# A change to a kernel

A Trainium2 kernel in Tile for eight cores. Each change is traced through the code before it is run; then its result is given, and at the end why.

## The inputs

From the reference program:

~~~python
kernel_name = 'mk_prb_d1_jaxref_r8_c2dca7'
_drawn_inputs = setup_float32
def setup_float32(seed: int=0):
    np.random.seed(seed)
    _w = jnp.asarray
    def _L0_attn_setup():
        import math
        import jax, jax.numpy as jnp
        import numpy as np
        B, S, D, H = (1, 256, 256, 16)
        HD = D // H
        SCALE = HD ** (-0.5)
        EPS = 1e-05
        def _layernorm(y, w, b):
            mu = jnp.mean(y, -1, keepdims=True)
            var = jnp.mean((y - mu) ** 2, -1, keepdims=True)
            return (y - mu) * jax.lax.rsqrt(var + EPS) * w + b
        key = jax.random.key(0)
        ks = jax.random.split(key, 8)
        std = D ** (-0.5)
        return {'x': jax.random.normal(ks[0], (B, S, D), jnp.float32), 'wq': jax.random.normal(ks[1], (D, D), jnp.float32) * std, 'wk': jax.random.normal(ks[2], (D, D), jnp.float32) * std, 'wv': jax.random.normal(ks[3], (D, D), jnp.float32) * std, 'wg': jax.random.normal(ks[4], (D, D), jnp.float32) * std, 'wo': jax.random.normal(ks[5], (D, D), jnp.float32) * std, 'ln_w': jnp.ones((D,), jnp.float32), 'ln_b': jnp.zeros((D,), jnp.float32)}
    _L0_attn_in = _L0_attn_setup()
    def _L0_ffn_setup():
        import jax, jax.numpy as jnp
        import numpy as np
        B, S, H = (1, 64, 256)
        I = 192
        E = 32
        K = 4
        SCALE = 1.8
        key = jax.random.key(0)
        ks = jax.random.split(key, 9)
        init = lambda k, shape: jax.random.normal(k, shape, jnp.float32) * (1.0 / np.sqrt(shape[-1]))
        return {'x': jax.random.normal(ks[0], (B, S, H), jnp.float32), 'router_w': init(ks[1], (E, H)), 'router_b': jnp.zeros((E,), jnp.float32), 'gate_w': init(ks[2], (E, I, H)), 'up_w': init(ks[3], (E, I, H)), 'down_w': init(ks[4], (E, H, I)), 'shared_gate_w': init(ks[5], (I, H)), 'shared_up_w': init(ks[6], (I, H)), 'shared_down_w': init(ks[7], (H, I))}
    _L0_ffn_in = _L0_ffn_setup()
    _d = {'L0_attn_x': _L0_attn_in['x'], 'L0_attn_wq': _L0_attn_in['wq'], 'L0_attn_wk': _L0_attn_in['wk'], 'L0_attn_wv': _L0_attn_in['wv'], 'L0_attn_wg': _L0_attn_in['wg'], 'L0_attn_wo': _L0_attn_in['wo'], 'L0_attn_ln_w': _L0_attn_in['ln_w'], 'L0_attn_ln_b': _L0_attn_in['ln_b'], 'L0_ffn_router_w': _L0_ffn_in['router_w'], 'L0_ffn_router_b': _L0_ffn_in['router_b'], 'L0_ffn_gate_w': _L0_ffn_in['gate_w'], 'L0_ffn_up_w': _L0_ffn_in['up_w'], 'L0_ffn_down_w': _L0_ffn_in['down_w'], 'L0_ffn_shared_gate_w': _L0_ffn_in['shared_gate_w'], 'L0_ffn_shared_up_w': _L0_ffn_in['shared_up_w'], 'L0_ffn_shared_down_w': _L0_ffn_in['shared_down_w']}
    _x0 = _d['L0_attn_x']
    _d['L0_attn_x'] = jax.random.normal(jax.random.fold_in(jax.random.key(0), 1), (2, 512, 256), dtype=_x0.dtype)
    del _x0
    return _d
def setup_float32(seed=0):
    import zlib
    import numpy as np
    out = dict(_drawn_inputs(seed))
    spreads = {'L0_attn_ln_w': (1.0, 0.2), 'L0_attn_ln_b': (0.0, 0.1), 'L0_ffn_router_b': (0.0, 0.1)}
    factors = {}
    for name, (base, spread) in spreads.items():
        noise = np.random.default_rng([zlib.crc32(name.encode()), seed]).standard_normal(out[name].shape)
        drawn = base * np.exp(spread * noise) if base else spread * noise
        out[name] = jnp.asarray(drawn.astype(out[name].dtype))
    for name, factor in factors.items():
        out[name] = (out[name] * factor).astype(out[name].dtype)
    return out
def setup_inputs():
    return {k: jnp.asarray(v).astype(jnp.bfloat16) for k, v in setup_float32(0).items()}
~~~

## The kernel

This version passes the check below.

~~~python
import math
from contextlib import ExitStack
import numpy as np
import ml_dtypes
import concourse.bass as bass
from concourse import mybir
BF = mybir.dt.bfloat16
F32 = mybir.dt.float32
I32 = mybir.dt.int32
ACT = mybir.ActivationFunctionType
ALU = mybir.AluOpType
SH = ("core_a", "core_b", "hbm")
GROUP = [list(range(8))]
NE, CAP, EPS = 32, 32, 1e-5
ENG = {getattr(mybir.EngineType, n) for n in ("PE", "Activation", "DVE", "Pool", "SP")}
def input_shard_spec():
    return {
        "L0_ffn_gate_w": (SH, None, None),
        "L0_ffn_up_w": (SH, None, None),
        "L0_ffn_down_w": (SH, None, None),
    }
def _consts():
    p = np.arange(128)
    tri = (p[:, None] < p[None, :]).astype(np.float32)
    causal = (p[:, None] <= p[None, :]).astype(np.float32)
    ident = np.eye(128, dtype=np.float32)
    iota1 = np.broadcast_to(np.arange(CAP, dtype=np.float32) - 256.0, (128, CAP))
    blk = (p[:, None] // 16 == p[None, :] // 16).astype(np.float32)
    lin = np.linspace(np.float32(math.log(1 / 32)), np.float32(math.log(1 / 64)), 16)
    gam = 1.0 - np.exp(lin.astype(np.float64))
    t = np.arange(128)
    dq = np.zeros((128, 2, 128))
    dke = np.zeros((128, 2, 128))
    dko = np.zeros((128, 2, 128))
    for m in range(2):
        h = (m * 128 + p) // 16
        g = gam[h][:, None]
        dq[:, m] = g ** t[None, :] * 0.25
        dk = g ** (-t[None, :].astype(np.float64))
        ev = (h % 2 == 0)[:, None]
        dke[:, m] = dk * ev
        dko[:, m] = dk * (~ev)
    first = np.concatenate([tri - 256.0 * ident, iota1], 1)
    dv = gam[None, :] ** (128.0 - p[:, None])
    second = np.concatenate(
        [causal, blk, dq.reshape(128, 256), dke.reshape(128, 256), dko.reshape(128, 256), dv], 1
    )
    cf = np.zeros((8, 8, 16, 16, 16))
    for r in range(8):
        for i in range(r % 4):
            for d in range(16):
                cf[r, r // 4 * 4 + i, d, :, d] = gam ** (128.0 * (r % 4 - i - 1))
    bf = ml_dtypes.bfloat16
    return first.astype(bf), second.astype(bf), cf.reshape(8, 128, 256).astype(bf)
def kernel(tc, ins, outs):
    nc = tc.nc
    c1, c2, dwn = _consts()
    consts = [nc.inline_tensor(c, name=n) for c, n in ((c1, "kc_first"), (c2, "kc_second"), (dwn, "kc_prev"))]
    with (
        tc.sbuf_pool(name="sb", bufs=1) as sb,
        tc.psum_pool(name="pp", bufs=7) as pp,
        tc.psum_pool(name="pf", bufs=1) as pf,
        tc.manual_schedule(engines=ENG),
        ExitStack() as stack,
    ):
        _body(tc, nc, ins, outs, consts, sb, pp, pf, stack)
def _body(tc, nc, ins, outs, consts, sb, pp, pf, stack):
    x = ins["L0_attn_x"].rearrange("b s d -> (b s) d")
    out = outs[0].rearrange("b s d -> (b s) d")
    c1d, c2d, dwd = consts
    def T(shape, dt=BF, name=None):
        return sb.tile(shape, dt, name=name)
    def PS(dt=F32):
        return pp.tile([128, 512 if dt == F32 else 1024], dt, name="ps", tag="ps")
    def V(out, in0, in1, op):
        return nc.vector.tensor_tensor(out=out, in0=in0, in1=in1, op=op)
    mm, tp_ = nc.tensor.matmul, nc.tensor.transpose
    xs = T([128, 8, 256], name="xs")
    xr = x.rearrange("(n p) d -> p n d", p=128)
    rw = T([NE, 256], name="rw")
    bb = T([128, NE], name="bb")
    k1 = T([128, 128 + CAP], name="k1")
    gu = T([128, 2, 2, 768], name="gu")
    dA = T([128, 1024], name="dA")
    dB = T([128, 1024], name="dB")
    wg = T([128, 2, 256], name="wg")
    wo = T([128, 2, 256], name="wo")
    wn = T([128, 3, 2, 256], name="wn")
    def ldx(eng, a):
        eng.dma_start(out=xs[:, a:a + 2, :], in_=xr[:, a:a + 2, :])
    def ldw(eng, i, n):
        eng.dma_start(out=wn[:, i], in_=ins["L0_attn_" + n].rearrange("(b p) d -> p b d", p=128))
    epst = T([128, 1], F32, name="epst")
    nc.vector.memset(epst[:], EPS)
    nones = T([128, 128], name="nones")
    nc.vector.memset(nones[:], -1.0 / 256)
    fin = pf.tile([128, 256], F32, name="fin")
    def keep_warm(n):
        for _ in range(n):
            mm(fin[:, 0:128], lhsT=nones[:], rhs=nones[:], start=True, stop=True)
    keep_warm(2)
    pid_p = nc.tensor.partition_id()
    pid_v = nc.vector.partition_id()
    wA = T([128, 2, NE], name="wA")
    wB = T([128, 2, NE], F32, name="wB")
    wC = T([128, 2, NE], name="wC")
    wD = T([128, 2, NE], name="wD")
    warm = T([128, 1], F32, name="warm")
    k2 = T([128, 1040], name="k2")
    causal, blkm = k2[:, 0:128], k2[:, 128:256]
    dq, dke, dko, dv = k2[:, 256:512], k2[:, 512:768], k2[:, 768:1024], k2[:, 1024:1040]
    cf = T([128, 256], name="cf")
    sgn = T([96, 2, 2, 256], name="sgn")
    sdn = T([128, 2, 192], name="sdn")
    lnn = T([128, 2, 2], name="lnn")
    lnf = T([128, 2, 2], F32, name="lnf")
    tri, iota1 = k1[:, 0:128], k1[:, 128:128 + CAP]
    ldx(nc.sync, 0)
    ldx(nc.scalar, 2)
    nc.scalar.activation(out=warm[:], in_=epst[:], func=ACT.Silu)
    ldx(nc.sync, 4)
    ldx(nc.gpsimd, 6)
    nc.scalar.dma_start(out=rw[:], in_=ins["L0_ffn_router_w"][:, :])
    nc.sync.dma_start(out=k1[:], in_=c1d[:, :])
    nc.sync.dma_start(out=bb[:], in_=ins["L0_ffn_router_b"][:].partition_broadcast(128))
    ldw(nc.scalar, 0, "wq")
    tr = nc.sync.dma_start_transpose
    tr(out=gu[:, 1], in_=ins["L0_ffn_gate_w"].rearrange("e i h -> (e i) h"))
    tr(out=gu[:, 0], in_=ins["L0_ffn_up_w"].rearrange("e i h -> (e i) h"))
    dwr = ins["L0_ffn_down_w"].rearrange("e h i -> (e h) i")
    tr(out=dA[:].unsqueeze(1), in_=dwr[:, 0:128])
    tr(out=dB[:].unsqueeze(1), in_=dwr[:, 64:192])
    tr(out=wg[:], in_=ins["L0_attn_wg"][:, :])
    tr(out=wo[:], in_=ins["L0_attn_wo"][:, :])
    nc.sync.dma_start(out=sdn[:], in_=ins["L0_ffn_shared_down_w"].rearrange("(b p) i -> p b i", p=128))
    nc.sync.dma_start(out=lnn[:, 0], in_=ins["L0_attn_ln_w"].rearrange("(m p) -> p m", p=128), allow_slow_non_contiguous=True)
    nc.sync.dma_start(out=lnn[:, 1], in_=ins["L0_attn_ln_b"].rearrange("(m p) -> p m", p=128), allow_slow_non_contiguous=True)
    ones = T([128, 128], name="ones")
    nc.gpsimd.memset(ones[:], 1.0)
    ident = T([128, 128], name="ident")
    nc.gpsimd.affine_select(out=ident[:], in_=ones[:], pattern=[[-1, 128]], compare_op=ALU.is_equal, fill=0.0, base=0, channel_multiplier=1)
    ident = ident[:]
    nhalf = T([128, 4], F32, name="nhalf")
    nc.gpsimd.memset(nhalf[:], -0.5)
    ldw(nc.gpsimd, 1, "wk")
    ldw(nc.gpsimd, 2, "wv")
    nc.gpsimd.dma_start(out=sgn[:, 0], in_=ins["L0_ffn_shared_gate_w"].rearrange("(b p) d -> p b d", p=96))
    nc.gpsimd.dma_start(out=sgn[:, 1], in_=ins["L0_ffn_shared_up_w"].rearrange("(b p) d -> p b d", p=96))
    pid_g = nc.gpsimd.partition_id()
    hA = T([128, 4, 2, 128], name="hA")
    hB = T([128, 4, 2, 128], name="hB")
    nc.vector.memset(hB[0:64].rearrange("p e c s -> p (e c s)"), 0.0)
    xT = T([128, 2, 2, 512], name="xT")
    st = T([128, 8, 6], F32, name="st")
    mv = T([128, 8, 2], F32, name="mv")
    std = T([128, 8], F32, name="std")
    rstd = T([128, 8], F32, name="rstd")
    nmr = T([128, 8], F32, name="nmr")
    zs = T([128, 8, NE], F32, name="zs")
    m8 = T([128, 8, 8], F32, name="m8")
    mk = T([128, 8, NE], name="mk")
    disp = T([128, 8, 4, CAP], name="disp")
    xn = T([128, 8, 256], name="xn")
    poss = {}
    wqkv = T([128, 2, 768], name="wqkv")
    wq, wkv = wqkv[:, :, 0:256], wqkv[:, :, 256:768]
    lgs = {}
    rtb = {}
    def router_w_t0():
        rtb[1] = rt = PS(BF)
        for k in range(2):
            tp_(rt[:, k * NE:(k + 1) * NE], rw[:, k * 128:(k + 1) * 128], ident[0:NE, 0:NE])
    def router_w_t1():
        nc.vector.tensor_copy(wA[:].rearrange("p k e -> p (k e)"), rtb[1][:, 0:2 * NE])
    def router_w_b():
        wb = PS()
        for i in range(2):
            for k in range(2):
                mm(wb[:, i * NE:(i + 1) * NE], lhsT=nones[:], rhs=wA[:, k, :], start=k == 0, stop=k == 1)
        rtb[0] = wb
    def router_w_c():
        V(wB[:].rearrange("p k e -> p (k e)"), rtb[0][:, 0:2 * NE], wA[:].rearrange("p k e -> p (k e)"), ALU.add)
    def router_w_d():
        nc.scalar.copy(wC[:], wB[:])
    def router_w_e():
        V(wD[:], wB[:], wC[:], ALU.subtract)
    txs = {}
    def x_transpose(hf):
        tx = PS(BF)
        for k in range(2):
            for j in range(4):
                tp_(tx[:, (k * 4 + j) * 128:(k * 4 + j + 1) * 128], xs[:, hf * 4 + j, k * 128:(k + 1) * 128], ident)
        txs[hf] = tx
    def x_evac(hf):
        nc.scalar.copy(xT[:, hf].rearrange("p k t -> p (k t)"), txs[hf][:])
    def bn(j):
        nc.vector.bn_stats(out=st[:, j, :], in_=xs[:, j, :])
    def ag(j):
        nc.vector.bn_aggr(out=mv[:, j, :], in_=st[:, j, :])
    def rstdev(hf):
        j0 = hf * 4
        nc.vector.tensor_scalar(out=std[:, j0:j0 + 4], in0=mv[:, j0:j0 + 4, 1], scalar1=EPS, scalar2=None, op0=ALU.add)
        nc.gpsimd.tensor_tensor(out=rstd[:, j0:j0 + 4], in0=std[:, j0:j0 + 4], in1=nhalf[:], op=ALU.pow)
    def logits(hf):
        lg = PS()
        for j in range(4):
            for i, w in enumerate((wC, wD)):
                for k in range(2):
                    mm(lg[:, j * NE:(j + 1) * NE], lhsT=xT[:, hf, k, j * 128:(j + 1) * 128], rhs=w[:, k, :],
                       start=(i == 0 and k == 0), stop=(i == 1 and k == 1))
        lgs[hf] = lg
    def norm_coef(hf):
        j0 = hf * 4
        nc.vector.scalar_tensor_tensor(out=nmr[:, j0:j0 + 4], in0=mv[:, j0:j0 + 4, 0], scalar=-1.0, in1=rstd[:, j0:j0 + 4], op0=ALU.mult, op1=ALU.mult)
    def norm_act(j):
        nc.scalar.activation(out=xn[:, j, :], in_=xs[:, j, :], func=ACT.Identity, scale=rstd[:, j:j + 1], bias=nmr[:, j:j + 1])
    def norm_pool(j):
        nc.gpsimd.tensor_scalar(out=xn[:, j, :], in0=xs[:, j, :], scalar1=rstd[:, j:j + 1], scalar2=nmr[:, j:j + 1], op0=ALU.mult, op1=ALU.add)
    def zh(hf):
        return zs[:, hf * 4:hf * 4 + 4, :]
    def z_scale(hf):
        V(zh(hf), lgs[hf][:, 0:4 * NE].rearrange("p (j e) -> p j e", e=NE), rstd[:, hf * 4:hf * 4 + 4].unsqueeze(2).to_broadcast([128, 4, NE]), ALU.mult)
    def z_bias(hf):
        V(zh(hf), zh(hf), bb[:].unsqueeze(1).to_broadcast([128, 4, NE]), ALU.add)
    def z_max(hf):
        for j in range(hf * 4, hf * 4 + 4):
            nc.vector.max(out=m8[:, j, :], in_=zs[:, j, :])
    def z_mask(hf):
        V(mk[:, hf * 4:hf * 4 + 4], zh(hf), m8[:, hf * 4:hf * 4 + 4, 3:4].to_broadcast([128, 4, NE]), ALU.is_ge)
        positions(hf)
    def positions(hf):
        poss[hf] = PS()
        mm(poss[hf][:, 0:128], lhsT=tri, rhs=mk[:, hf * 4:hf * 4 + 4].rearrange("p j e -> p (j e)"), start=True, stop=True)
    def dispatch(hf, slots, cs=(0, 1)):
        j0 = hf * 4
        p3 = poss[hf][:, 0:128].rearrange("p (j e) -> p j e", e=NE)
        for c in cs:
            V(disp[:, j0 + 2 * c:j0 + 2 * c + 2],
              p3[:, 2 * c:2 * c + 2, bass.ds(pid_v * 4, 4)].unsqueeze(3).to_broadcast([128, 2, 4, CAP]),
              slots.unsqueeze(1).unsqueeze(1).to_broadcast([128, 2, 4, CAP]), ALU.is_equal)
    xTa = T([128, 2, 128], name="xTa")
    lo = T([128, NE], F32, name="lo")
    mo8 = T([128, 8], F32, name="mo8")
    pmo = T([128, NE], name="pmo")
    th = T([128, NE], F32, name="th")
    den = T([128, NE], F32, name="den")
    ex = T([128, NE], F32, name="ex")
    exm = T([128, NE], F32, name="exm")
    ssum = T([128, 1], F32, name="ssum")
    rsum = T([128, 1], F32, name="rsum")
    cmb = T([128, NE], name="cmb")
    po = T([128, 8, 8, 16], name="po")
    pw = T([128, 8, 8, 16], name="pw")
    pwT = T([128, 8, 128], name="pwT")
    def combine_a(pmp):
        nc.vector.tensor_copy(lo[:].unsqueeze(1), zs[:, bass.ds(pid_v, 1), :])
        nc.vector.tensor_copy(pmo[:], pmp[:, 0:NE])
        nc.vector.max(out=mo8[:], in_=lo[:])
        nc.vector.tensor_scalar(out=lo[:], in0=lo[:], scalar1=mo8[:, 0:1], scalar2=None, op0=ALU.subtract)
    def bc4(a, e):
        return a[:].rearrange("p (r e) -> p e r", e=4)[:, e].unsqueeze(1).unsqueeze(3).to_broadcast([128, 2, 8, 16])
    def combine_po(es, slots):
        io = slots.rearrange("p (ch a) -> p ch a", a=16).unsqueeze(2).to_broadcast([128, 2, 8, 16])
        for e in es:
            nc.vector.tensor_tensor(out=po[:, e * 2:e * 2 + 2], in0=bc4(pmo, e), in1=io, op=ALU.is_equal)
    def combine_pw(es):
        for e in es:
            nc.gpsimd.tensor_tensor(out=pw[:, e * 2:e * 2 + 2], in0=po[:, e * 2:e * 2 + 2], in1=bc4(cmb, e), op=ALU.mult)
    def combine_th():
        nc.scalar.activation(out=th[:], in_=lo[:], func=ACT.Tanh, scale=0.5)
    def combine_1():
        nc.vector.tensor_scalar(out=den[:], in0=th[:], scalar1=-1.0, scalar2=1.0, op0=ALU.mult, op1=ALU.add)
    def combine_2():
        nc.vector.reciprocal(den[:], den[:])
    def combine_3():
        nc.vector.scalar_tensor_tensor(out=ex[:], in0=th[:], scalar=1.0, in1=den[:], op0=ALU.add, op1=ALU.mult)
    def combine_4():
        nc.vector.scalar_tensor_tensor(out=exm[:], in0=pmo[:], scalar=0.0, in1=ex[:], op0=ALU.is_lt, op1=ALU.mult, accum_out=ssum[:])
    def combine_5():
        nc.vector.reciprocal(rsum[:], ssum[:])
    def combine_6():
        nc.vector.tensor_scalar(out=cmb[:], in0=exm[:], scalar1=rsum[:], scalar2=1.8, op0=ALU.mult, op1=ALU.mult)
    def combine_t(half):
        pt = PS(BF)
        for i in range(4):
            tp_(pt[:, i * 128:(i + 1) * 128], pw[:, half * 4 + i].rearrange("p r a -> p (r a)"), ident)
        nc.scalar.copy(pwT[:, half * 4:half * 4 + 4].rearrange("p b t -> p (b t)"), pt[:, 0:512])
    sgu = T([128, 2, 2, 2, 96], name="sgu")
    sd = T([96, 2, 256], name="sd")
    sA = T([96, 256], name="sA")
    hs = T([96, 256], name="hs")
    wts = {}
    def shared_w():
        wts[2] = wt = PS(BF)
        for k in range(2):
            for q in range(2):
                for i in range(2):
                    n = (k * 2 + q) * 2 + i
                    tp_(wt[:, n * 96:(n + 1) * 96], sgn[:, q, i, k * 128:(k + 1) * 128], ident[0:96, 0:96])
    def shared_w_copy():
        nc.scalar.copy(sgu[:].rearrange("p k q b i -> p (k q b i)"), wts[2][:, 0:768])
    def shared_d():
        wt = PS(BF)
        for i in range(2):
            for h in range(2):
                tp_(wt[0:96, (i * 2 + h) * 128:(i * 2 + h + 1) * 128], sdn[:, h, i * 96:(i + 1) * 96], ident)
        nc.scalar.copy(sd[:].rearrange("p b h -> p (b h)"), wt[0:96, 0:512])
    def shared_x():
        psg = PS()
        for q in range(2):
            for i in range(2):
                n = q * 2 + i
                for k in range(2):
                    mm(psg[0:96, n * 128:(n + 1) * 128], lhsT=sgu[:, k, q, i, :], rhs=xTa[:, k, :], start=k == 0, stop=k == 1)
        nc.scalar.activation(out=sA[:], in_=psg[0:96, 0:256], func=ACT.Silu)
        V(hs[:], sA[:], psg[0:96, 256:512], ALU.mult)
    ghi = T([128, 2, 4, 128], name="ghi")
    xg = T([128, 2, 4, 8, CAP], name="xg")
    def gather(hf, engines):
        for h in range(2):
            g = PS()
            for j in range(4):
                mm(g[:, j * 128:j * 128 + 128], lhsT=xn[:, hf * 4 + j, h * 128:(h + 1) * 128],
                   rhs=disp[:, hf * 4 + j].rearrange("p e c -> p (e c)"), start=True, stop=True)
            dst = xg[:, h, :, hf * 4:hf * 4 + 4, :].rearrange("p e j c -> p j e c")
            src = g[:].rearrange("p (j e c) -> p j e c", j=4, e=4)
            if engines[h] == "v":
                nc.vector.tensor_copy(dst, src)
            else:
                nc.scalar.copy(dst, src)
    qs = T([128, 256], name="qs")
    ke = T([128, 256], name="ke")
    ko = T([128, 256], name="ko")
    gT = T([128, 256], name="gT")
    kv = T([128, 512], name="kv")
    vo = kv[:, 256:512]
    kp = T([128, 256], name="kp")
    sst = T([16, 256], name="sst")
    rst = T([128, 256], name="rst")
    kk = T([128, 256], name="kk")
    au = T([128, 2, 512], name="au")
    ss = T([128, 2, 128], name="ss")
    at = T([128, 4, 4, 128], name="at")
    def att_qk():
        qk = PS()
        for q, w in enumerate((wq, wkv)):
            for m in range(2):
                for k in range(2):
                    mm(qk[:, q * 256 + m * 128:q * 256 + m * 128 + 128], lhsT=w[:, k, m * 128:(m + 1) * 128], rhs=xTa[:, k, :], start=k == 0, stop=k == 1)
        return qk
    def att_k(qk):
        nc.scalar.copy(kk[:], qk[:, 256:512])
        nc.gpsimd.tensor_tensor(out=ke[:], in0=kk[:], in1=dke, op=ALU.mult)
        nc.gpsimd.tensor_tensor(out=ko[:], in0=kk[:], in1=dko, op=ALU.mult)
    def att_qs(qk):
        V(qs[:], qk[:, 0:256], dq, ALU.mult)
    def att_g():
        pv = PS()
        for m in range(2):
            for k in range(2):
                mm(pv[:, m * 128:(m + 1) * 128], lhsT=wg[:, k, m * 128:(m + 1) * 128], rhs=xTa[:, k, :], start=k == 0, stop=k == 1)
        nc.scalar.activation(out=gT[:], in_=pv[:, 0:256], func=ACT.Silu)
    def att_kv():
        pk = PS()
        for k in range(2):
            mm(pk[:], lhsT=xTa[:, k, :], rhs=wkv[:, k, :], start=k == 0, stop=k == 1)
        nc.scalar.copy(kv[:], pk[:])
        nc.gpsimd.tensor_tensor(
            out=kp[:].rearrange("p (h d) -> p h d", d=16), in0=kv[:, 0:256].rearrange("p (h d) -> p h d", d=16),
            in1=dv.unsqueeze(2).to_broadcast([128, 16, 16]), op=ALU.mult,
        )
    def att_state_own():
        pS = PS()
        for h in range(16):
            c = slice(h * 16, h * 16 + 16)
            mm(pS[0:16, c], lhsT=kp[:, c], rhs=kv[:, 256 + h * 16:272 + h * 16], start=True, stop=True)
        nc.scalar.copy(sst[:], pS[0:16, 0:256])
        inc = cc.remote_dma_broadcast_einops(rst[:], sst[:], remote_sem=cc.sems[7], repeat="R p f -> S (R p) f")
        cc.wait_inc(cc.sems[7], inc, acquire=[rst[:]])
    def att_state():
        pS = PS()
        for m in range(2):
            c = slice(m * 128, (m + 1) * 128)
            mm(pS[:, c], lhsT=cf[:, c], rhs=rst[:, c], start=True, stop=True)
        V(ss[:], pS[:, 0:256].rearrange("p (m t) -> p m t", m=2), blkm.unsqueeze(1).to_broadcast([128, 2, 128]), ALU.mult)
    def att_score(b):
        sc = PS()
        for m in range(2):
            for par, kx in enumerate((ke, ko)):
                n = m * 2 + par
                mm(sc[:, n * 128:(n + 1) * 128], lhsT=kx[b * 32:(b + 1) * 32, m * 128:(m + 1) * 128],
                   rhs=qs[b * 32:(b + 1) * 32, m * 128:(m + 1) * 128], start=True, stop=True)
        cb = causal.unsqueeze(1).to_broadcast([128, 4, 128])
        if b < 2:
            V(at[:, b], sc[:].rearrange("p (n t) -> p n t", n=4), cb, ALU.mult)
        else:
            nc.scalar.copy(au[:, b - 2], sc[:])
            nc.gpsimd.tensor_tensor(out=at[:, b], in0=au[:, b - 2].rearrange("p (n t) -> p n t", n=4), in1=cb, op=ALU.mult)
    yst = T([128, 2, 6], F32, name="yst")
    ymv = T([128, 2], F32, name="ymv")
    yv = T([128, 1], F32, name="yv")
    yr = T([128, 1], F32, name="yr")
    yn = T([128, 256], name="yn")
    zT = T([128, 256], name="zT")
    gw = T([128, 256], name="gw")
    gb = T([128, 256], name="gb")
    def att_gate_w():
        nc.gpsimd.tensor_tensor(
            out=gw[:].rearrange("p (m t) -> p m t", m=2), in0=gT[:].rearrange("p (m t) -> p m t", m=2),
            in1=lnf[:, 0].unsqueeze(2).to_broadcast([128, 2, 128]), op=ALU.mult,
        )
    def att_gate_b():
        for m in range(2):
            c = slice(m * 128, (m + 1) * 128)
            nc.scalar.activation(out=gb[:, c], in_=gT[:, c], func=ACT.Copy, scale=lnf[:, 1, m:m + 1])
    def att_out_a():
        y = PS()
        for m in range(2):
            mm(y[:, m * 128:(m + 1) * 128], lhsT=qs[:, m * 128:(m + 1) * 128], rhs=ss[:, m, :], start=True, stop=False)
            for hh in range(8):
                h = m * 8 + hh
                mm(y[:, h * 16:(h + 1) * 16], lhsT=at[:, hh // 2, m * 2 + hh % 2, :], rhs=vo[:, h * 16:(h + 1) * 16], start=False, stop=hh == 7)
        nc.vector.bn_stats(out=yst[:, 0, :], in_=y[:, 0:256])
        nc.vector.bn_aggr(out=ymv[:], in_=yst[:, 0, :])
        nc.vector.tensor_scalar(out=yn[:], in0=y[:, 0:256], scalar1=ymv[:, 0:1], scalar2=None, op0=ALU.subtract)
        nc.vector.tensor_scalar(out=yv[:], in0=ymv[:, 1:2], scalar1=EPS, scalar2=None, op0=ALU.add)
        nc.gpsimd.tensor_tensor(out=yr[:], in0=yv[:], in1=nhalf[:, 0:1], op=ALU.pow)
    def att_out_b():
        ty = PS(BF)
        for m in range(2):
            tp_(ty[:, m * 128:(m + 1) * 128], yn[:, m * 128:(m + 1) * 128], ident)
        V(zT[:], ty[:, 0:256], gw[:], ALU.mult)
    def w_transpose(k):
        wts[k] = wt = PS(BF)
        for i in range(6):
            tp_(wt[:, i * 128:(i + 1) * 128], wn[:, i // 2, i % 2, k * 128:(k + 1) * 128], ident)
    def w_copy(k):
        nc.scalar.copy(wqkv[:, k, :], wts[k][:, 0:768])
    keep_warm(12)
    x_transpose(0)
    router_w_t0()
    keep_warm(6)
    for j in (0, 1):
        bn(j)
    ag(0)
    ag(1)
    bn(2)
    bn(3)
    ag(2)
    ag(3)
    rstdev(0)
    router_w_t1()
    router_w_b()
    x_transpose(1)
    bn(4)
    router_w_c()
    x_evac(0)
    router_w_d()
    x_evac(1)
    nc.gpsimd.dma_start(out=k2[:], in_=c2d[:, :])
    bn(5)
    router_w_e()
    norm_coef(0)
    norm_pool(0)
    bn(6)
    bn(7)
    for j in (4, 5, 6, 7):
        ag(j)
    rstdev(1)
    keep_warm(4)
    norm_act(1)
    norm_act(3)
    logits(0)
    logits(1)
    w_transpose(0)
    w_copy(0)
    shared_w()
    w_transpose(1)
    z_scale(0)
    z_bias(0)
    z_max(0)
    z_scale(1)
    norm_coef(1)
    norm_act(7)
    shared_w_copy()
    w_copy(1)
    z_mask(0)
    z_bias(1)
    norm_pool(2)
    norm_pool(4)
    norm_pool(5)
    norm_pool(6)
    z_max(1)
    keep_warm(8)
    dispatch(0, iota1, (0,))
    z_mask(1)
    dispatch(0, iota1, (1,))
    pmp = PS()
    mm(pmp[:, 0:NE], lhsT=tri, rhs=mk[:, bass.ds(pid_p, 1), :].rearrange("p j e -> p (j e)"), start=True, stop=True)
    for q in (1, 0):
        nc.gpsimd.tensor_copy(ghi[:, :, :, q * 64:(q + 1) * 64], gu[:, q].rearrange("p k (e i) -> p k e i", e=4)[:, :, :, 128:192])
    nc.gpsimd.dma_start(out=cf[:].unsqueeze(1), in_=dwd[bass.ds(pid_g, 1), :, :].rearrange("c p f -> p c f"))
    dispatch(1, iota1)
    gather(0, "aa")
    tp = PS(BF)
    for k in range(2):
        tp_(tp[:, k * 128:(k + 1) * 128], xn[:, bass.ds(pid_p, 1), k * 128:(k + 1) * 128], ident)
    nc.vector.tensor_copy(xTa[:].rearrange("p k t -> p (k t)"), tp[:, 0:256])
    gather(1, "va")
    combine_a(pmp)
    qk = att_qk()
    att_k(qk)
    combine_th()
    recv = T([128, 8, 256], name="recv")
    og = T([128, 8, 256], name="og")
    more = [T([128, 8, 256], name=f"recv{r}") for r in range(1, 4)]
    ys = T([128, 8, 256], name="ys")
    s1 = T([128, 4, 512], name="s1")
    def gateup(e, between=()):
        rhs = [xg[:, k, e].rearrange("p j c -> p (j c)") for k in range(2)]
        pga = PS()
        pup = PS()
        for k in range(2):
            mm(pga[:, 0:256], lhsT=gu[:, 1, k, e * 192:e * 192 + 128], rhs=rhs[k], start=k == 0, stop=k == 1)
        for k in range(2):
            mm(pga[:, 256:512], lhsT=ghi[:, k, e, :], rhs=rhs[k], start=k == 0, stop=k == 1)
        for k in range(2):
            mm(pup[:, 0:256], lhsT=gu[:, 0, k, e * 192:e * 192 + 128], rhs=rhs[k], start=k == 0, stop=k == 1)
        nc.scalar.activation(out=s1[:, e, :], in_=pga[:], func=ACT.Silu)
        for f in between:
            f()
        for hx, s, pu, lo in ((hB, s1[64:128, e, 256:512], pga[0:64, 256:512], 64), (hA, s1[:, e, 0:256], pup[:, 0:256], 0)):
            V(hx[lo:128, e].rearrange("p ch (j a) -> p j ch a", a=16),
              s.rearrange("p (j ch a) -> p j ch a", ch=2, a=16),
              pu.rearrange("p (j ch a) -> p j ch a", ch=2, a=16), ALU.mult)
    def down(e):
        py = PS()
        for ch in range(2):
            o = py[:, ch * 256:(ch + 1) * 256]
            mm(o, lhsT=hA[:, e, ch, :], rhs=dA[:, e * 256:(e + 1) * 256], start=True, stop=False)
            mm(o, lhsT=hB[:, e, ch, :], rhs=dB[:, e * 256:(e + 1) * 256], start=False, stop=True)
        dst = ys[:, e * 2:e * 2 + 2, :].rearrange("p b f -> p (b f)")
        nc.scalar.copy(dst, py[:])
    def send(sem, src, dst):
        inc = cc.remote_dma_broadcast_einops(dst, src, remote_sem=sem, rearrange="R (S a) b f -> S (R a) b f")
        cc.wait_inc(sem, inc, acquire=[dst])
    cnt = T([1, 1], I32, name="cnt")
    def count():
        pc = PS()
        mm(pc[0:1, 0:256], lhsT=ones[:, 0:1], rhs=mk[:].rearrange("p j e -> p (j e)"), start=True, stop=True)
        nc.vector.reduce_max(cnt[:], pc[0:1, 0:256], axis=mybir.AxisListType.X)
    cc = stack.enter_context(tc.collective(replica_groups=GROUP, shared_outs=[recv[:], og[:], rst[:], *(m[:] for m in more)], sems=8))
    att_qs(qk)
    combine_1()
    combine_po((0,), iota1)
    combine_2()
    gateup(0)
    att_kv()
    combine_3()
    combine_po((1,), iota1)
    combine_4()
    gateup(1)
    down(0)
    for b in (2, 3, 0, 1):
        if b == 0:
            combine_po((2,), iota1)
            combine_5()
            combine_po((3,), iota1)
            combine_6()
        att_score(b)
    nc.gpsimd.tensor_copy(lnf[:], lnn[:])
    gateup(2)
    att_state_own()
    count()
    down(1)
    send(cc.sems[0], ys[:, 0:4, :], recv[:, 0:4, :])
    gateup(3, (att_state,))
    combine_pw((0, 1))
    shared_d()
    att_g()
    att_gate_w()
    combine_pw((2, 3))
    down(2)
    att_gate_b()
    att_out_a()
    down(3)
    send(cc.sems[1], ys[:, 4:8, :], recv[:, 4:8, :])
    shared_x()
    combine_t(0)
    att_out_b()
    combine_t(1)
    many = nc.values_load(
        cnt[0:1, 0:1], engines=sorted(ENG, key=str), min_val=0, max_val=128,
        skip_runtime_bounds_check_because="a tile has 128 tokens",
    )
    got = PS()
    out_rows = got[:, 0:256]
    for m in range(2):
        mm(out_rows, lhsT=gb[:, m * 128:(m + 1) * 128], rhs=wo[:, m, :], start=m == 0, stop=False)
    pz = PS()
    for m in range(2):
        mm(pz[:, 0:256], lhsT=zT[:, m * 128:(m + 1) * 128], rhs=wo[:, m, :], start=m == 0, stop=m == 1)
    part = T([128, 256], F32, name="part")
    nc.vector.scalar_tensor_tensor(out=part[:].unsqueeze(1), in0=pz[:, 0:256].unsqueeze(1), scalar=yr[:], in1=xs[:, bass.ds(pid_v, 1), :], op0=ALU.mult, op1=ALU.add)
    def routed(ps, src, bs, first):
        for b in bs:
            mm(ps[:, 0:256], lhsT=pwT[:, b, :], rhs=src[:, b, :], start=first and b == 0, stop=b == 7)
    for i in range(2):
        mm(out_rows, lhsT=hs[:, i * 128:(i + 1) * 128], rhs=sd[:, i, :], start=False, stop=False)
    routed(got, recv, range(4), False)
    routed(got, recv, range(4, 8), False)
    ob = T([128, 256], name="ob")
    extra = T([128, 256], F32, name="extra")
    slots = T([128, CAP], name="slots")
    V(ob[:], part[:], got[:, 0:256], ALU.add)
    V(extra[:], part[:], got[:, 0:256], ALU.add)
    def finish():
        for c in range(2):
            q = slice(c * 64, c * 64 + 64)
            inc = cc.remote_dma_broadcast_einops(og[q], ob[q], remote_sem=cc.sems[2 + c], repeat="R p f -> S p R f")
            cc.wait_inc(cc.sems[2 + c], inc, acquire=[og[q]])
        for c in range(2):
            q = slice(c * 64, c * 64 + 64)
            nc.sync.dma_start(out=out.rearrange("(n p) d -> p n d", p=128)[q], in_=og[q])
    def another_round(r):
        nc.vector.tensor_scalar(out=slots[:], in0=iota1, scalar1=float(r * CAP), scalar2=None, op0=ALU.add)
        for hf in range(2):
            positions(hf)
            dispatch(hf, slots[:])
            gather(hf, "va")
        for e in range(4):
            gateup(e)
            down(e)
        send(cc.sems[3 + r], ys[:], more[r - 1][:])
        combine_po(range(4), slots[:])
        combine_pw(range(4))
        combine_t(0)
        combine_t(1)
        ps = PS()
        routed(ps, more[r - 1], range(8), True)
        V(extra[:], extra[:], ps[:, 0:256], ALU.add)
    with tc.If(many <= CAP) as fits:
        cc.rebase()
        finish()
    with fits.Else():
        cc.rebase()
        another_round(1)
        with tc.If(many > 2 * CAP):
            another_round(2)
            another_round(3)
        nc.vector.tensor_copy(ob[:], extra[:])
        finish()
    stack.close()
~~~

## The check

Each version is built for the chip and then run in the instruction-level simulator with its race detector on. The run must end, and the outputs must be finite and agree with the reference within bounds. A version can fail by a data race, a semaphore race, a deadlock, NaN or inf, wrong values, a read of memory that it has not written, or a refusal by the build. The simulator fills memory that was never written with NaN and refuses most reads of bytes that still belong to an earlier tile. Tile gives a tile its slot at its first write; tiles of one tag take their slots in the order in which the code first writes them, while other ready work may be reordered; a deadlock over slots is found when the kernel is built.

## Change 1, to the kernel above

~~~diff
--- before.py
+++ after.py
@@ -4,6 +4,7 @@
 import ml_dtypes
 import concourse.bass as bass
 from concourse import mybir
+from concourse.replica_groups import get_cc_xor_peer_info
 BF = mybir.dt.bfloat16
 F32 = mybir.dt.float32
 I32 = mybir.dt.int32
@@ -614,14 +615,6 @@
     slots = T([128, CAP], name="slots")
     V(ob[:], part[:], got[:, 0:256], ALU.add)
     V(extra[:], part[:], got[:, 0:256], ALU.add)
-    def finish():
-        for c in range(2):
-            q = slice(c * 64, c * 64 + 64)
-            inc = cc.remote_dma_broadcast_einops(og[q], ob[q], remote_sem=cc.sems[2 + c], repeat="R p f -> S p R f")
-            cc.wait_inc(cc.sems[2 + c], inc, acquire=[og[q]])
-        for c in range(2):
-            q = slice(c * 64, c * 64 + 64)
-            nc.sync.dma_start(out=out.rearrange("(n p) d -> p n d", p=128)[q], in_=og[q])
     def another_round(r):
         nc.vector.tensor_scalar(out=slots[:], in0=iota1, scalar1=float(r * CAP), scalar2=None, op0=ALU.add)
         for hf in range(2):
@@ -639,15 +632,25 @@
         ps = PS()
         routed(ps, more[r - 1], range(8), True)
         V(extra[:], extra[:], ps[:, 0:256], ALU.add)
-    with tc.If(many <= CAP) as fits:
-        cc.rebase()
-        finish()
-    with fits.Else():
-        cc.rebase()
+    with tc.If(many > CAP):
         another_round(1)
         with tc.If(many > 2 * CAP):
             another_round(2)
             another_round(3)
         nc.vector.tensor_copy(ob[:], extra[:])
-        finish()
+    cc.rebase()
+    for arm in tc.SwitchCoreId([mybir.EngineType.Pool]):
+        r = arm.logical % 8
+        to = get_cc_xor_peer_info(arm.logical, r, node_id_4=arm.node_id_4)
+        for c in range(2):
+            q = slice(c * 64, c * 64 + 64)
+            cc.remote_dma(og[q, r, :], ob[q], remote_sem=cc.sems[2 + c], pid=to.peer_pid,
+                          routing_id=to.peer_routing_id, dma_engine_mask=to.peer_dma_mask)
+        if r == 0:
+            n = sum(get_cc_xor_peer_info(arm.logical + p, p, node_id_4=arm.node_id_4).peer_dma_mask.bit_count() for p in range(8))
+            for c in range(2):
+                cc.wait_inc(cc.sems[2 + c], n, acquire=[og[c * 64:c * 64 + 64]])
+    for c in range(2):
+        q = slice(c * 64, c * 64 + 64)
+        nc.sync.dma_start(out=out.rearrange("(n p) d -> p n d", p=128)[q], in_=og[q])
     stack.close()
~~~

### Trace

1. The hunks, in order.
   - Import hunk: adds `get_cc_xor_peer_info`. No buffer is touched.
   - Second hunk: removes `finish()`. With it go two `remote_dma_broadcast_einops` from `ob` to `og` on `cc.sems[2]` and `cc.sems[3]`, their two `wait_inc` calls, and two stores from `og` to `out`.
   - Third hunk, branch: `If(many <= CAP)` with its `Else` becomes a single `If(many > CAP)`. `cc.rebase()` moves from the head of both arms to after the block.
   - Third hunk, tail: adds a `SwitchCoreId` on Pool with two `cc.remote_dma` per arm, waits only where `r == 0`, and two unconditional stores from `og` on `nc.sync`.
   - No PSUM tile, pool tag or SBUF tile is added.

2. Import. The name is a builder helper and its body is left out. Its use shows the intent: the arguments are a core and an xor distance, and the result carries the peer's id, routing id and DMA engine mask. No tile depends on the import itself.

3. Branch. When `many <= CAP`, `ob` comes from `V(ob[:], part[:], got[:, 0:256], ALU.add)`, issued before the branch. When `many > CAP`, the rounds add into `extra`, and `nc.vector.tensor_copy(ob[:], extra[:])` rewrites `ob` inside the block. Could the new sends read the older `ob`? They follow the block in the code and Tile tracks accesses to `ob`, so a send follows whichever write ran last. Closed.

4. Values of `many`. `count()` takes the largest number of one core's-block tokens per expert over eight blocks, from `mk`, which every core computes over all 1024 tokens. All cores therefore take the same side. A send within a round is matched by the same send on the other seven cores. No core waits for a round that a peer skipped. Closed.

5. Rebase placement. `send(cc.sems[3 + r], ...)` uses semaphores 4, 5 and 6 inside the conditional block, now with no `cc.rebase()` ahead of it. Do these collide with the final exchange? The final exchange uses 2 and 3, the main path 0 and 1, and the state exchange 7, so all eight are distinct. No two stages share a count. The body of `rebase` is left out, so whether the builder demands it before a conditional send cannot be settled from the printed lines.

6. Routing of the new sends. Each arm sets `r = arm.logical % 8` and `to = get_cc_xor_peer_info(arm.logical, r, ...)`. By the name, the peer is the logical id xor `r`.
   - Core 0: r = 0, peer 0 xor 0 = 0.
   - Core 1: r = 1, peer 1 xor 1 = 0.
   - Core 5: r = 5, peer 5 xor 5 = 0.
   - Core 7: r = 7, peer 7 xor 7 = 0.

   Every core sends to core 0 of its group. Core 0 receives slices `og[q, 0, :]` to `og[q, 7, :]`, which are disjoint. Each transfer is 64 partitions by 256 bf16, and source and destination have the same shape.

7. Semaphore count on core 0. The wait is `n = sum(... get_cc_xor_peer_info(arm.logical + p, p, ...).peer_dma_mask.bit_count() for p in range(8))`. With `arm.logical` = 0, term p is the mask that core p uses in its own arm, since there r = p. So n adds one increment per engine in each of the eight masks, once for semaphore 2 and once for semaphore 3. The Trainium skill's DMA page says that only the full count means all data landed, and n is that full count under this reading. Could another increment reach 2 or 3? No other line names them. Closed for core 0.

8. Source and destination hazards. Could core 1 write core 0's `og` before core 0 is ready? `og` has no other writer and no reader before the final store, so an early arrival overwrites nothing. The waits on core 0 name `acquire=[og[c * 64:c * 64 + 64]]`, and these are the halves that the two stores read. Pool runs the wait and SP runs the store, and Tile generates the dependency between them. Closed on core 0.

9. The other seven cores. Who writes `og` there before the store? The store is outside the switch and outside any test of `r`:
   `nc.sync.dma_start(out=out.rearrange("(n p) d -> p n d", p=128)[q], in_=og[q])`.
   On core 3 the writers of `og` to look for are local instructions and remote sends. The only mentions of `og` are its `T([128, 8, 256], name="og")`, the `shared_outs` list, the remote destination, the acquire and this store. From step 6 every remote destination is core 0. No local engine writes it.

10. Does the old form close this? The removed exchange had `repeat="R p f -> S p R f"`, with S the destinations, so each core received all eight blocks, and each core waited. The new form keeps the store on every core but the data and the wait only on core 0. On cores 1 to 7 all 128 x 8 x 256 elements of `og` are unwritten when SP reads them. `og` has its own tag in a pool whose slots are not reused, so no earlier tile's bytes stand there; the simulator's fill is NaN.

11. Could those stores be harmless? `input_shard_spec` names only three inputs, and each core writes the whole `out`, so `out` is a full copy per core. If only core 0's copy is compared and the simulator lets a DMA carry unwritten bytes, the version passes, because core 0 is complete. The lines that compare outputs are not printed. The check does list a read of memory not written as a failure in its own right, and seven cores perform such a read on every schedule.

12. Hang check for cores 1 to 7. They carry no wait on 2 or 3 and receive no increment there, so nothing blocks them. `stack.close()` follows on all cores as before. Core 0's wait needs only the sends that all eight cores issue unconditionally. Closed.

13. Weighing. Count, routing and slices are consistent for core 0, and the source order for `ob` holds. The rebase move is unsettled. The certain finding is the unconditional store of `og` on seven cores that nothing filled. It would surface as a read of never-written memory, or as NaN in their outputs. The design plainly gathers to core 0 on purpose, so a comparison limited to core 0 remains a real possibility. The forecast is failure by the unwritten read, with moderate confidence.

Verdict before the run: it reads memory that it has not written, or goes out of bounds (chance of passing: 39 in 100).

### Result

The version read memory that it had not written, or went out of bounds.

~~~text
concourse.bass_interp.WorkerFailure: Worker process crashed during simulation: 2 (exit code 1), 3 (exit code 1), 4 (exit code 1), 5 (exit code 1), 6 (exit code 1), 7 (exit code 1), 8 (exit code 1)
Worker 2 raised RuntimeError: Attempt to read data for sbuf tensor og_448 (id: 87) accessed memory that's uninitialized
(The other workers' errors are in this exception's `raised`, and on stderr.)
~~~

## Why change 1 failed

Another version passed the same check. Against the failing version:

~~~diff
--- before.py
+++ after.py
@@ -95,6 +95,8 @@
     nc.vector.memset(epst[:], EPS)
     nones = T([128, 128], name="nones")
     nc.vector.memset(nones[:], -1.0 / 256)
+    og = T([128, 8, 256], name="og")
+    nc.vector.memset(og[:].rearrange("p r f -> p (r f)"), 0.0)
     fin = pf.tile([128, 256], F32, name="fin")
     def keep_warm(n):
         for _ in range(n):
@@ -513,7 +515,6 @@
     att_k(qk)
     combine_th()
     recv = T([128, 8, 256], name="recv")
-    og = T([128, 8, 256], name="og")
     more = [T([128, 8, 256], name=f"recv{r}") for r in range(1, 4)]
     ys = T([128, 8, 256], name="ys")
     s1 = T([128, 4, 512], name="s1")
~~~

The rule is the check's own: a DMA store's read of SBUF memory never written fails. The message names it for `og_448`, "uninitialized", on worker 2, and lists workers 2 to 8. That is seven of eight, likely cores 1 to 7, the workers being counted from 1.

By name, `get_cc_xor_peer_info(arm.logical, r, ...)` with `r = arm.logical % 8` gives peer r xor r = 0, so every `cc.remote_dma(og[q, r, :], ob[q], ...)` lands on core 0. No local instruction writes `og`. Yet `nc.sync.dma_start(..., in_=og[q])` stands outside the switch, so every core reads it. `cc.wait_inc` under `if r == 0` supplies no data; it only declares a count. The removed `finish()` used `repeat="R p f -> S p R f"`, a push to every receiver, which filled `og` everywhere.

The repair moves the tile up and adds `nc.vector.memset(og[:].rearrange("p r f -> p (r f)"), 0.0)`. That silences the check: seven cores now store zeros, not results. That this passes suggests their copies are not compared.

On a chip (not run) the same store would copy stale SBUF bytes into those cores' `out`, with core 0's rows complete. Whether that harms depends on who uses those copies, which no printed line or skill page settles.

The trace in hindsight. Steps 6 and 9 decided it: all eight cores send to core 0, and the store is unconditional.

Step 8 is false in "Pool runs the wait and SP runs the store": `cc.wait_inc` executes nothing by default, and the store, as a later reader of the `acquire` buffer, waits for the count.

Step 12 is false in "They carry no wait on 2 or 3 and receive no increment there": a dependent after the join waits for the largest total over the arms, and the join pads the other arms up to it. Its finding of no hang stands. Step 10 has the same slip in "the data and the wait only on core 0": the stores on the other seven cores come after the join and wait for the padded count too, so only the data is confined to core 0.

Step 11's doubt is settled: the simulator refuses the unwritten read. Step 5's is too: the build accepted the moved `cc.rebase()`. Step 6 rested on the helper's name, its body being left out; seven failing workers fit it.

To carry over. When an all-to-all push is narrowed to a gather on one core, check every later read of the receive buffer on the cores that no longer receive. A zero fill there makes the read legal but does not restore their results.
